# Attention phase: scores and probability tiles issued in quanta of four steps through two cost-balanced queues per row-group pair, with the event times moved to the quantum grid

A Trainium2 kernel in Tile, reviewed for correctness before it was run.

## The reference

~~~python
import numpy as np
import jax
import jax.numpy as jnp
def _softmax(x, axis=-1):
    return jax.nn.softmax(x, axis=axis)
def _gelu(x):
    return jax.nn.gelu(x, approximate=True)
def _silu(x):
    return jax.nn.silu(x)
def _sigmoid(x):
    return jax.nn.sigmoid(x)
def _layernorm(x, axis=-1, eps=1e-05):
    m = jnp.mean(x, axis=axis, keepdims=True)
    v = jnp.var(x, axis=axis, keepdims=True)
    return (x - m) / jnp.sqrt(v + eps)
def _scatter_add(tgt, idx, src, axis=0):
    return tgt.at[idx].add(src)
def _segment_sum(src, seg, n):
    return jax.ops.segment_sum(src, seg, n)
kernel_name = 'mk_seq_postln_d1_jaxref_r8_f50421'
def setup_inputs(seed: int=0):
    np.random.seed(seed)
    _w = jnp.asarray
    def _L0_attn_setup():
        import jax, jax.numpy as jnp
        import numpy as np
        EMB_DIM = 128
        N_HEADS = 16
        HEAD_DIM = EMB_DIM // N_HEADS
        WINDOW = 128
        B, T = (4, 256)
        key = jax.random.key(seed)
        k1, k2, k3 = jax.random.split(key, 3)
        x = jax.random.normal(k1, (B, T, EMB_DIM), dtype=jnp.float32)
        s1 = 1.0 / np.sqrt(EMB_DIM)
        w_qkv = jax.random.uniform(k2, (3 * EMB_DIM, EMB_DIM), jnp.float32, -s1, s1)
        w_out = jax.random.uniform(k3, (EMB_DIM, EMB_DIM), jnp.float32, -s1, s1)
        return {'x': x, 'w_qkv': w_qkv, 'w_out': w_out}
    _L0_attn_in = _L0_attn_setup()
    def _L0_ffn_setup():
        import jax, jax.numpy as jnp
        import numpy as np
        H = 16
        TOP_K = 2
        EPS = 1e-05
        def _layer_norm(x, g, b):
            m = x.mean(-1, keepdims=True)
            v = ((x - m) ** 2).mean(-1, keepdims=True)
            return (x - m) * jax.lax.rsqrt(v + EPS) * g + b
        def _block(x, ln1_g, ln1_b, ln2_g, ln2_b, w_qkv, w_o, w_gate, w1, b1, w2, b2):
            B, S, D = x.shape
            hd = D // H
            h = _layer_norm(x, ln1_g, ln1_b)
            qkv = h @ w_qkv
            q, k, v = jnp.split(qkv, 3, axis=-1)
            q = q.reshape(B, S, H, hd)
            k = k.reshape(B, S, H, hd)
            v = v.reshape(B, S, H, hd)
            scores = jnp.einsum('bqhd,bkhd->bhqk', q, k) * hd ** (-0.5)
            causal = jnp.tril(jnp.ones((S, S), bool))
            scores = jnp.where(causal, scores, jnp.finfo(scores.dtype).min)
            attn = jax.nn.softmax(scores, axis=-1)
            o = jnp.einsum('bhqk,bkhd->bqhd', attn, v).reshape(B, S, D)
            x_resid = x + o @ w_o
            moe_in = _layer_norm(x_resid, ln2_g, ln2_b)
            N = B * S
            xf = moe_in.reshape(N, D)
            probs = jax.nn.softmax(xf @ w_gate, axis=-1)
            top_w, top_i = jax.lax.top_k(probs, TOP_K)
            top_w = top_w / top_w.sum(-1, keepdims=True)
            E = w1.shape[0]
            out = jnp.zeros_like(xf)
            for e in range(E):
                gate_e = jnp.sum(jnp.where(top_i == e, top_w, 0.0), axis=-1)
                he = jax.nn.gelu(xf @ w1[e] + b1[e])
                out = out + gate_e[:, None] * (he @ w2[e] + b2[e])
            return out.reshape(B, S, D) + x_resid
        key = jax.random.key(seed)
        ks = jax.random.split(key, 12)
        B, S, D, F, E = (8, 64, 128, 512, 8)
        inp = {'x': jax.random.normal(ks[0], (B, S, D), jnp.float32), 'ln1_g': jnp.ones((D,), jnp.float32), 'ln1_b': jnp.zeros((D,), jnp.float32), 'ln2_g': jnp.ones((D,), jnp.float32), 'ln2_b': jnp.zeros((D,), jnp.float32), 'w_qkv': jax.random.normal(ks[1], (D, 3 * D), jnp.float32) * D ** (-0.5), 'w_o': jax.random.normal(ks[2], (D, D), jnp.float32) * D ** (-0.5), 'w_gate': jax.random.normal(ks[3], (D, E), jnp.float32) * D ** (-0.5), 'w1': jax.random.normal(ks[4], (E, D, F), jnp.float32) * D ** (-0.5), 'b1': jnp.zeros((E, F), jnp.float32), 'w2': jax.random.normal(ks[5], (E, F, D), jnp.float32) * F ** (-0.5), 'b2': jnp.zeros((E, D), jnp.float32)}
        return inp
    _L0_ffn_in = _L0_ffn_setup()
    _d = {'L0_attn_x': _L0_attn_in['x'], 'L0_attn_w_qkv': _L0_attn_in['w_qkv'], 'L0_attn_w_out': _L0_attn_in['w_out'], 'L0_ffn_ln1_g': _L0_ffn_in['ln1_g'], 'L0_ffn_ln1_b': _L0_ffn_in['ln1_b'], 'L0_ffn_ln2_g': _L0_ffn_in['ln2_g'], 'L0_ffn_ln2_b': _L0_ffn_in['ln2_b'], 'L0_ffn_w_qkv': _L0_ffn_in['w_qkv'], 'L0_ffn_w_o': _L0_ffn_in['w_o'], 'L0_ffn_w_gate': _L0_ffn_in['w_gate'], 'L0_ffn_w1': _L0_ffn_in['w1'], 'L0_ffn_b1': _L0_ffn_in['b1'], 'L0_ffn_w2': _L0_ffn_in['w2'], 'L0_ffn_b2': _L0_ffn_in['b2']}
    _x0 = _d['L0_attn_x']
    _d['L0_attn_x'] = jax.random.normal(jax.random.fold_in(jax.random.key(seed), 1), (8, 512, 128), dtype=_x0.dtype)
    del _x0
    return _d
def reference(L0_attn_x, L0_attn_w_qkv, L0_attn_w_out, L0_ffn_ln1_g, L0_ffn_ln1_b, L0_ffn_ln2_g, L0_ffn_ln2_b, L0_ffn_w_qkv, L0_ffn_w_o, L0_ffn_w_gate, L0_ffn_w1, L0_ffn_b1, L0_ffn_w2, L0_ffn_b2):
    def _L0_attn_ref(x, w_qkv, w_out):
        import jax, jax.numpy as jnp
        import numpy as np
        EMB_DIM = 128
        N_HEADS = 16
        HEAD_DIM = EMB_DIM // N_HEADS
        WINDOW = 128
        B, T = (4, 256)
        Bs, Ts, C = x.shape
        scale = HEAD_DIM ** (-0.5)
        qkv = x @ w_qkv.T
        qkv = qkv.reshape(Bs, Ts, 3, N_HEADS, HEAD_DIM)
        qkv = jnp.transpose(qkv, (2, 0, 3, 1, 4))
        q, k, v = (qkv[0], qkv[1], qkv[2])
        scores = jnp.einsum('bhtd,bhsd->bhts', q, k) * scale
        i = jnp.arange(Ts)[:, None]
        j = jnp.arange(Ts)[None, :]
        allowed = (j <= i) & (j >= i - WINDOW)
        scores = jnp.where(allowed[None, None], scores, -jnp.inf)
        attn = jax.nn.softmax(scores, axis=-1)
        out = jnp.einsum('bhts,bhsd->bhtd', attn, v)
        out = jnp.transpose(out, (0, 2, 1, 3)).reshape(Bs, Ts, C)
        return out @ w_out.T
    def _L0_ffn_ref(x, ln1_g, ln1_b, ln2_g, ln2_b, w_qkv, w_o, w_gate, w1, b1, w2, b2):
        import jax, jax.numpy as jnp
        import numpy as np
        H = 16
        TOP_K = 2
        EPS = 1e-05
        def _layer_norm(x, g, b):
            m = x.mean(-1, keepdims=True)
            v = ((x - m) ** 2).mean(-1, keepdims=True)
            return (x - m) * jax.lax.rsqrt(v + EPS) * g + b
        def _block(x, ln1_g, ln1_b, ln2_g, ln2_b, w_qkv, w_o, w_gate, w1, b1, w2, b2):
            B, S, D = x.shape
            hd = D // H
            h = _layer_norm(x, ln1_g, ln1_b)
            qkv = h @ w_qkv
            q, k, v = jnp.split(qkv, 3, axis=-1)
            q = q.reshape(B, S, H, hd)
            k = k.reshape(B, S, H, hd)
            v = v.reshape(B, S, H, hd)
            scores = jnp.einsum('bqhd,bkhd->bhqk', q, k) * hd ** (-0.5)
            causal = jnp.tril(jnp.ones((S, S), bool))
            scores = jnp.where(causal, scores, jnp.finfo(scores.dtype).min)
            attn = jax.nn.softmax(scores, axis=-1)
            o = jnp.einsum('bhqk,bkhd->bqhd', attn, v).reshape(B, S, D)
            x_resid = x + o @ w_o
            moe_in = _layer_norm(x_resid, ln2_g, ln2_b)
            N = B * S
            xf = moe_in.reshape(N, D)
            probs = jax.nn.softmax(xf @ w_gate, axis=-1)
            top_w, top_i = jax.lax.top_k(probs, TOP_K)
            top_w = top_w / top_w.sum(-1, keepdims=True)
            E = w1.shape[0]
            out = jnp.zeros_like(xf)
            for e in range(E):
                gate_e = jnp.sum(jnp.where(top_i == e, top_w, 0.0), axis=-1)
                he = jax.nn.gelu(xf @ w1[e] + b1[e])
                out = out + gate_e[:, None] * (he @ w2[e] + b2[e])
            return out.reshape(B, S, D) + x_resid
        return _block(x, ln1_g, ln1_b, ln2_g, ln2_b, w_qkv, w_o, w_gate, w1, b1, w2, b2)
    x = L0_attn_x
    x = _layernorm(x + _L0_attn_ref(x, L0_attn_w_qkv, L0_attn_w_out), axis=-1)
    x = _layernorm(x + _L0_ffn_ref(x, L0_ffn_ln1_g, L0_ffn_ln1_b, L0_ffn_ln2_g, L0_ffn_ln2_b, L0_ffn_w_qkv, L0_ffn_w_o, L0_ffn_w_gate, L0_ffn_w1, L0_ffn_b1, L0_ffn_w2, L0_ffn_b2), axis=-1)
    return x
_drawn_inputs = setup_inputs
def setup_inputs(seed=0):
    import zlib
    import numpy as np
    out = dict(_drawn_inputs(seed))
    spreads = {'L0_ffn_ln1_g': (1.0, 0.2),
     'L0_ffn_ln1_b': (0.0, 0.1),
     'L0_ffn_ln2_g': (1.0, 0.2),
     'L0_ffn_ln2_b': (0.0, 0.1),
     'L0_ffn_b1': (0.0, 0.331),
     'L0_ffn_b2': (0.0, 0.1)}
    factors = {}
    for name, (base, spread) in spreads.items():
        noise = np.random.default_rng([zlib.crc32(name.encode()), seed]).standard_normal(out[name].shape)
        drawn = base * np.exp(spread * noise) if base else spread * noise
        out[name] = jnp.asarray(drawn.astype(out[name].dtype))
    for name, factor in factors.items():
        out[name] = (out[name] * factor).astype(out[name].dtype)
    return out
~~~

## The kernel before

This version passed the check below.

~~~python
from collections import deque
from contextlib import ExitStack
import concourse.bass as bass
import concourse.tile as tile
from concourse import mybir
from concourse.masks import make_identity
from concourse._compat import with_exitstack
F32 = mybir.dt.float32
BF16 = mybir.dt.bfloat16
AF = mybir.ActivationFunctionType
ALU = mybir.AluOpType
AX = mybir.AxisListType
PSUM = bass.MemoryType.PSUM
P = 128
B, S, D = 8, 512, 128
NT = S // P
H, HD = 16, 8
R = 4
HP = 32
E, F = 8, 512
NF = F // P
EPS = 1e-5
NEG = -1e30
SCALE = HD ** -0.5
LAG = 16
@with_exitstack
def attn_moe_kernel(
    ctx: ExitStack,
    tc: tile.TileContext,
    x: bass.AP,
    a_w_qkv: bass.AP,
    a_w_out: bass.AP,
    ln1_g: bass.AP,
    ln1_b: bass.AP,
    ln2_g: bass.AP,
    ln2_b: bass.AP,
    f_w_qkv: bass.AP,
    f_w_o: bass.AP,
    w_gate: bass.AP,
    w1: bass.AP,
    b1: bass.AP,
    w2: bass.AP,
    b2: bass.AP,
    out: bass.AP,
):
    nc = tc.nc
    cp = ctx.enter_context(tc.tile_pool(name="const", bufs=1))
    keep = ctx.enter_context(tc.tile_pool(name="keep", bufs=1))
    ps = ctx.enter_context(tc.tile_pool(name="ps", bufs=2, space=PSUM))
    dram = ctx.enter_context(tc.tile_pool(name="dram", bufs=1, space=bass.MemoryType.DRAM))
    def big(name):
        return ps.tile([P, 2, 512], F32, tag="big", name=name, bufs=2)
    def small(name):
        return ps.tile([P, 512], F32, tag="small", name=name, bufs=4)
    ident = cp.tile([P, P], F32, name="ident")
    make_identity(nc, ident)
    masks = cp.tile([P, 2, 4, P], BF16, name="masks")
    eye = cp.tile([P, 4, HP], BF16, name="eye")
    with tc.tile_pool(name="mload", bufs=1) as ml:
        mask_f = ml.tile([P, 2, 4, P], F32, name="mask_f")
        eye_f = ml.tile([P, 4, HP], F32, name="eye_f")
        nc.gpsimd.memset(mask_f, 0.0)
        nc.gpsimd.memset(eye_f, 0.0)
        for r in range(R):
            g = slice(HP * r, HP * (r + 1))
            nc.gpsimd.affine_select(
                out=mask_f[g, 0], in_=mask_f[g, 0], compare_op=ALU.is_ge, fill=NEG,
                base=0, pattern=[[-HP, 4], [1, P]], channel_multiplier=-1,
            )
            nc.gpsimd.affine_select(
                out=mask_f[g, 1], in_=mask_f[g, 1], compare_op=ALU.is_ge, fill=NEG,
                base=0, pattern=[[HP, 4], [-1, P]], channel_multiplier=1,
            )
            nc.gpsimd.affine_select(
                out=eye_f[g], in_=eye_f[g], compare_op=ALU.not_equal, fill=1.0,
                base=0, pattern=[[0, 4], [-1, HP]], channel_multiplier=1,
            )
        nc.vector.tensor_copy(
            masks.rearrange("p a c m -> p (a c m)"), mask_f.rearrange("p a c m -> p (a c m)")
        )
        nc.vector.tensor_copy(eye.rearrange("p a i -> p (a i)"), eye_f.rearrange("p a i -> p (a i)"))
    GT, LT = 0, 1
    kmask = cp.tile([P, 4], F32, name="kmask")
    nc.vector.tensor_reduce(
        out=kmask, in_=ident.rearrange("p (r v d) -> p v r d", r=R, v=4), axis=AX.XY, op=ALU.add
    )
    augp = cp.tile([P, 4], F32, name="augp")
    nc.vector.tensor_reduce(
        out=augp, in_=ident.rearrange("p (r w d) -> p d w r", r=R, w=4)[:, 0], axis=AX.X, op=ALU.add
    )
    aug = cp.tile([P, 4], F32, name="aug")
    nc.vector.tensor_scalar(aug, augp, -1.0, None, ALU.mult)
    def aug_of(v):
        return (v + 2) % 4
    nhalf = cp.tile([P, NT], F32, name="nhalf")
    nc.gpsimd.memset(nhalf, -0.5)
    rev = cp.tile([P, NT, E], F32, name="rev")
    for e in range(E):
        nc.gpsimd.memset(rev[:, :, e], float(E - e))
    NV = E * NF + 4
    rows = cp.tile([NV, P], F32, name="rows")
    nc.scalar.dma_start(rows[0 : E * NF, :], b1.rearrange("e (c p) -> (e c) p", p=P))
    for i, v in enumerate((ln1_g, ln1_b, ln2_g, ln2_b)):
        nc.scalar.dma_start(rows[E * NF + i : E * NF + i + 1, :], v.rearrange("(o p) -> o p", o=1))
    pr = small("prow")
    nc.tensor.transpose(pr[:, 0:NV], rows, ident[0:NV, 0:NV])
    cols = cp.tile([P, NV], F32, name="cols")
    nc.vector.tensor_copy(cols, pr[:, 0:NV])
    b1_sb = cols[:, 0 : E * NF].rearrange("p (e c) -> p e c", c=NF)
    lnp = cols[:, E * NF : NV]
    wg_sb = cp.tile([P, E], F32, name="wg_sb")
    nc.scalar.dma_start(wg_sb, w_gate)
    b2_sb = cp.tile([E, D], F32, name="b2_sb")
    nc.scalar.dma_start(b2_sb, b2)
    w_in = [cp.tile([P, 3, D], F32, name=f"w_in{L}") for L in range(2)]
    wo = [cp.tile([P, D], F32, name=f"wo{L}") for L in range(2)]
    with tc.tile_pool(name="wload", bufs=1) as wl:
        w0 = wl.tile([P, 4, D], F32, name="w0")
        nc.sync.dma_start(w0[:, 0:3, :], a_w_qkv.rearrange("(c p) d -> p c d", p=P))
        nc.sync.dma_start(w0[:, 3, :], a_w_out)
        nc.scalar.dma_start(w_in[1], f_w_qkv.rearrange("d (c o) -> d c o", c=3))
        nc.scalar.dma_start(wo[1], f_w_o)
        pw = small("pw")
        for c in range(4):
            nc.tensor.transpose(pw[:, c * P : (c + 1) * P], w0[:, c, :], ident)
        nc.vector.tensor_copy(w_in[0].rearrange("p c o -> p (c o)"), pw[:, 0 : 3 * P])
        nc.scalar.copy(wo[0], pw[:, 3 * P : 4 * P])
    xsum = keep.tile([P, B, NT, D], F32, name="xsum")
    xfT = keep.tile([P, B, S], F32, name="xfT")
    w1_sb = keep.tile([P, E, F], F32, name="w1_sb")
    gates_d = dram.tile([B, E, S], F32, name="gates_d")
    def layer_norm(pool, src, dst, name, eng):
        st = pool.tile([P, NT, 6], F32, tag="st", name=f"st_{name}", bufs=2)
        mv = pool.tile([P, NT, 2], F32, tag="mv", name=f"mv_{name}", bufs=2)
        rstd = pool.tile([P, NT], F32, tag="rstd", name=f"rstd_{name}", bufs=2)
        for t in range(NT):
            nc.vector.bn_stats(st[:, t, :], src[:, t, :])
        for t in range(NT):
            nc.vector.bn_aggr(mv[:, t, :], st[:, t, :])
        nc.gpsimd.tensor_scalar(rstd, mv[:, :, 1], EPS, None, ALU.add)
        nc.gpsimd.tensor_tensor(rstd, rstd, nhalf, ALU.pow)
        for t in range(NT):
            eng.tensor_scalar(
                dst[:, t, :], src[:, t, :], mv[:, t, 0:1], rstd[:, t : t + 1],
                ALU.subtract, ALU.mult,
            )
    with tc.tile_pool(name="att", bufs=2) as ap, tc.manual_schedule(
        engines={mybir.EngineType.PE}
    ):
        vbuf = []
        for i in range(2):
            t = ap.tile([P, NT, R, 4, HP], F32, name=f"vbuf{i}", bufs=1)
            nc.gpsimd.memset(t, 0.0)
            for v in range(4):
                c = 16 + v % 2
                nc.gpsimd.memset(t[:, :, :, v, c : c + 1], 1.0)
            vbuf.append(t)
        mxbuf, mybuf = [], []
        for vp in range(2):
            t = ap.tile([P, NT, P], F32, name=f"mxbuf{vp}", bufs=1)
            nc.gpsimd.memset(t, 0.0)
            mxbuf.append(t)
            mybuf.append(ap.tile([P, 5, 2 * R], F32, name=f"mybuf{vp}", bufs=1))
        xin, x1, actT, osb, qc, kv = {}, {}, {}, {}, {}, {}
        def load_x(b):
            xin[b] = ap.tile([P, NT, D], F32, tag="xin", name=f"xin{b}", bufs=4)
            nc.sync.dma_start(xin[b], x[b].rearrange("(t p) d -> p t d", p=P))
        def pre(L, b, n):
            if L == 0:
                src = xin[b]
            else:
                src = ap.tile([P, NT, D], F32, tag="xh", name=f"xh{b}")
                layer_norm(ap, x1[b], src, f"a{b}", nc.gpsimd)
                yield 5
            pt = small(f"pt{L}_{b}")
            for t in range(NT):
                nc.tensor.transpose(pt[:, t * P : (t + 1) * P], src[:, t, :], ident)
            a = ap.tile([P, S], F32, tag="actT", name=f"actT{L}_{b}")
            if L == 0:
                nc.scalar.copy(a, pt)
            else:
                nc.scalar.activation(a, pt, AF.Identity, bias=lnp[:, 1:2], scale=lnp[:, 0:1])
            yield 2
            pq, pk = small(f"pq{L}_{b}"), small(f"pk{L}_{b}")
            nc.tensor.matmul(pq, w_in[L][:, 0, :], a, start=True, stop=True)
            nc.tensor.matmul(pk, w_in[L][:, 1, :], a, start=True, stop=True)
            q = ap.tile([P, S], F32, tag="qc", name=f"qc{L}_{b}", bufs=3)
            k = ap.tile([P, 4, S], F32, tag="kv", name=f"kv{L}_{b}", bufs=3)
            nc.scalar.copy(q, pq)
            for v in range(4):
                w = aug_of(v)
                nc.scalar.activation(
                    k[:, v, :], pk, AF.Identity, bias=aug[:, w : w + 1], scale=kmask[:, v : v + 1]
                )
            qc[L, b], kv[L, b], actT[L, b] = q, k, a
        def values(L, b, n):
            pv = small(f"pvp{L}_{b}")
            for t in range(NT):
                nc.tensor.matmul(
                    pv[:, t * P : (t + 1) * P], actT[L, b][:, t * P : (t + 1) * P], w_in[L][:, 2, :],
                    start=True, stop=True,
                )
            vd = vbuf[n % 2].rearrange("p t r v c -> p (t r) v c")
            vs = pv.rearrange("p (u i w d) -> p u i w d", i=2, w=2, d=HD)
            for w in range(2):
                nc.vector.tensor_copy(vd[:, :, w::2, HD * w : HD * (w + 1)], vs[:, :, :, w, :])
            osb[L, b] = ap.tile([P, NT, D], F32, tag="osb", name=f"osb{L}_{b}")
        def project(L, b, resid, dst):
            po = small(f"po{L}_{b}")
            for t in range(NT):
                nc.tensor.transpose(po[:, t * P : (t + 1) * P], osb[L, b][:, t, :], ident)
            oT = ap.tile([P, S], F32, tag="oh", name=f"oT{L}_{b}", bufs=3)
            nc.scalar.copy(oT, po)
            yield 2
            py = small(f"py{L}_{b}")
            for t in range(NT):
                nc.tensor.matmul(
                    py[:, t * P : (t + 1) * P], oT[:, t * P : (t + 1) * P], wo[L],
                    start=True, stop=True,
                )
            nc.vector.tensor_tensor(
                dst.rearrange("p t d -> p (t d)"), py, resid.rearrange("p t d -> p (t d)"), ALU.add
            )
        def post0(b):
            r = ap.tile([P, NT, D], F32, tag="r", name=f"r0_{b}", bufs=1)
            yield from project(0, b, xin[b], r)
            x1[b] = ap.tile([P, NT, D], F32, tag="x1", name=f"x1_{b}", bufs=4)
            layer_norm(ap, r, x1[b], f"o{b}", nc.gpsimd)
        def post1(b):
            r = ap.tile([P, NT, D], F32, tag="r", name=f"r1_{b}", bufs=1)
            yield from project(1, b, x1[b], r)
            nc.gpsimd.tensor_tensor(xsum[:, b], x1[b], r, ALU.add)
            xh = ap.tile([P, NT, D], F32, tag="xh", name=f"xm{b}")
            layer_norm(ap, r, xh, f"m{b}", nc.gpsimd)
            yield 6
            pt = small(f"ptm{b}")
            for t in range(NT):
                nc.tensor.transpose(pt[:, t * P : (t + 1) * P], xh[:, t, :], ident)
            nc.scalar.activation(
                xfT[:, b, :], pt, AF.Identity, bias=lnp[:, 3:4], scale=lnp[:, 2:3]
            )
            yield 2
            yield from gating(b)
        def gating(b):
            def g(nm, w=E):
                return ap.tile([P, NT, w], F32, tag=nm, name=f"{nm}{b}", bufs=1)
            def bc(t):
                return t.to_broadcast([P, NT, E])
            pl = small(f"pl{b}")
            for t in range(NT):
                nc.tensor.matmul(
                    pl[:, t * E : (t + 1) * E], xfT[:, b, t * P : (t + 1) * P], wg_sb,
                    start=True, stop=True,
                )
            lg, pr, mx, sm = g("lg"), g("pr"), g("gmx", 1), g("gsm", 1)
            nc.vector.tensor_copy(lg.rearrange("p t e -> p (t e)"), pl[:, 0 : NT * E])
            nc.vector.tensor_reduce(out=mx, in_=lg, axis=AX.X, op=ALU.max)
            nc.vector.tensor_tensor(lg, lg, bc(mx), ALU.subtract)
            nc.scalar.activation(pr, lg, AF.Exp)
            yield 2
            nc.vector.tensor_reduce(out=sm, in_=pr, axis=AX.X, op=ALU.add)
            nc.vector.reciprocal(sm, sm)
            nc.vector.tensor_tensor(pr, pr, bc(sm), ALU.mult)
            cur, tops, hits = pr, [], []
            for k in range(2):
                m, hit, key = g(f"m{k}", 1), g(f"hit{k}"), g(f"key{k}", 1)
                nc.vector.tensor_reduce(out=m, in_=cur, axis=AX.X, op=ALU.max)
                nc.vector.tensor_tensor(hit, cur, bc(m), ALU.is_equal)
                nc.vector.tensor_tensor(hit, hit, rev, ALU.mult)
                nc.vector.tensor_reduce(out=key, in_=hit, axis=AX.X, op=ALU.max)
                nc.vector.tensor_tensor(hit, hit, bc(key), ALU.is_equal)
                tops.append(m)
                hits.append(hit)
                if k == 0:
                    cur = g("rest")
                    nc.vector.scalar_tensor_tensor(cur, hit, -2.0, pr, ALU.mult, ALU.add)
            nc.vector.tensor_tensor(tops[0], tops[0], tops[1], ALU.add)
            nc.vector.reciprocal(tops[0], tops[0])
            nc.vector.tensor_tensor(hits[0], hits[0], hits[1], ALU.add)
            nc.vector.tensor_tensor(pr, pr, hits[0], ALU.mult)
            nc.vector.tensor_tensor(pr, pr, bc(tops[0]), ALU.mult)
            yield 6
            pg = small(f"pg{b}")
            for t in range(NT):
                nc.tensor.transpose(pg[0:E, t * P : (t + 1) * P], pr[:, t, :], ident)
            gT = ap.tile([E, S], F32, tag="gT", name=f"gT{b}", bufs=1)
            nc.vector.tensor_copy(gT, pg[0:E, :])
            nc.sync.dma_start(gates_d[b], gT)
        OWN = ([(q, q * P, q * P, P) for q in range(NT)], GT, NT)
        def a_tiles(L):
            if L == 0:
                return [OWN, ([(q, (q - 1) * P, (q - 1) * P, P) for q in range(1, NT)], LT, 3)]
            return [
                OWN,
                ([(3, 0, 0, 3 * P), (1, 3 * P, 0, P)], None, 4),
                ([(2, 0, 0, 2 * P)], None, 2),
            ]
        def b_tiles(L):
            if L == 0:
                return [
                    ([(0, 0, 0, 2 * P), (1, 2 * P, P, 2 * P)],
                     [(True, 0, 2), (False, P, 2)]),
                    ([(2, 0, 2 * P, 2 * P), (3, 2 * P, 3 * P, P)],
                     [(True, 0, 2), (False, P, 1)]),
                ]
            return [
                ([(0, 0, 0, 4 * P)], [(True, 0, 1)]),
                ([(1, 0, P, 3 * P)], [(True, 0, 1)]),
                ([(2, 0, 2 * P, 2 * P), (3, 2 * P, 3 * P, P)], [(True, 0, 2)]),
            ]
        def scores(dst, r, lhs, rhs, parts, kind=None, n_mask=0):
            g = slice(HP * r, HP * (r + 1))
            ops = []
            for n, (blk, c0, o0, w) in enumerate(parts):
                ops.append(lambda blk=blk, c0=c0, o0=o0, w=w, n=n: nc.tensor.matmul(
                    dst[:, c0 : c0 + w], lhs[g, blk * P : (blk + 1) * P], rhs[g, o0 : o0 + w],
                    start=(n == 0), stop=(kind is None and n == len(parts) - 1),
                ))
            for c in range(4 if kind is not None else 0):
                ops.append(lambda c=c: nc.tensor.matmul(
                    dst.rearrange("p (n k) -> p n k", k=P)[:, 0:n_mask, HP * c : HP * (c + 1)],
                    masks[g, kind, c, :], eye[g, 0:n_mask, :], start=False, stop=(c == 3),
                ))
            return ops
        class Pair:
            def __init__(self, n, L, b, vp):
                self.L, self.b, self.vp = L, b, vp
                self.name = f"{L}_{b}_{vp}"
                self.vb = vbuf[n % 2]
                self.mx = mxbuf[vp]
                self.my = mybuf[vp]
                self.pt = {}
                nA = len(a_tiles(L))
                self.steps = [(vv, i, pr) for vv in range(2) for i in range(nA) for pr in range(2)]
            def a_ops(self, k):
                vv, i, pr = self.steps[k]
                v = 2 * self.vp + vv
                parts, kind, nb = a_tiles(self.L)[i]
                t = big(f"sa{self.name}_{k}")
                ops = [
                    scores(t[:, j, :], 2 * pr + j, qc[self.L, self.b],
                           kv[self.L, self.b][:, v, :], parts, kind, nb)
                    for j in range(2)
                ]
                def after():
                    u = t.rearrange("p j (n k) -> p j n k", k=P)[:, :, 0:nb, :]
                    if i == 0:
                        c = 8 * aug_of(v)
                        m = self.mx.rearrange("p q (r c) -> p r q c", c=HP)
                        m = m[:, 2 * pr : 2 * pr + 2, :, c]
                    else:
                        m = self.my.rearrange("p n (r c) -> p r n c", c=2)
                        if i == 1:
                            m = m[:, 2 * pr : 2 * pr + 2, 0:nb, vv]
                        else:
                            m = m[:, 2 * pr : 2 * pr + 2, 4, vv]
                            u = t[:, :, 0 : 2 * P]
                    nc.vector.tensor_reduce(out=m, in_=u, axis=AX.X, op=ALU.max)
                return ops, after
            def b_ops(self, k):
                vv, i, pr = self.steps[k]
                pr = 1 - pr
                v = 2 * self.vp + vv
                parts, masked = b_tiles(self.L)[i]
                w = parts[-1][1] + parts[-1][3]
                if (vv, i) not in self.pt:
                    self.pt[vv, i] = ap.tile(
                        [P, R, w], F32, tag=f"p{i}_{w}", name=f"p{self.name}_{vv}_{i}",
                        bufs=3 if i < 2 else 2,
                    )
                pt = self.pt[vv, i]
                ts = [small(f"sb{self.name}_{k}_{j}") for j in range(2)]
                ops = [
                    scores(ts[j], 2 * pr + j, kv[self.L, self.b][:, v, :], self.qm, parts)
                    for j in range(2)
                ]
                def after():
                    for j in range(2):
                        nc.scalar.activation(
                            pt[:, 2 * pr + j, :], ts[j][:, 0:w], AF.Exp, scale=SCALE
                        )
                    if pr == 0:
                        for own, c0, n in masked:
                            if n == 2 and w == 4 * P:
                                o = pt.rearrange("p r (n k) -> p (r n) k", k=2 * P)
                                views = [o[:, :, c0 : c0 + P]]
                            else:
                                views = [pt[:, :, c : c + P] for c in range(c0, w, 2 * P)[:n]]
                            s = 1 if own else -1
                            for o in views:
                                nc.gpsimd.affine_select(
                                    out=o, in_=o, compare_op=ALU.is_ge, fill=0.0, base=0,
                                    pattern=[[0, o.shape[1]], [s, P]], channel_multiplier=-s,
                                )
                return ops, after
            def b_max(self):
                a = 8 * aug_of(2 * self.vp)
                mx = self.mx.rearrange("p q (r c e) -> p q r c e", r=R, c=4)
                mx = mx[:, :, :, a // 8 : a // 8 + 2, 0]
                my = self.my.rearrange("p n (r c) -> p n r c", c=2)
                if self.L == 0:
                    nc.vector.tensor_tensor(mx[:, 1:NT], mx[:, 1:NT], my[:, 0:3], ALU.max)
                else:
                    nc.vector.tensor_tensor(mx[:, 1:3], mx[:, 1:3], my[:, 3:5], ALU.max)
                    for n in range(3):
                        nc.vector.tensor_tensor(mx[:, 3], mx[:, 3], my[:, n], ALU.max)
            def b_prep(self):
                pm = small(f"pm{self.name}")
                for q in range(NT):
                    nc.tensor.transpose(pm[:, q * P : (q + 1) * P], self.mx[:, q, :], ident)
                self.qm = ap.tile([P, S], F32, tag="qm", name=f"qm{self.name}")
                nc.vector.tensor_tensor(self.qm, pm, qc[self.L, self.b], ALU.add)
            def c(self, vv):
                v = 2 * self.vp + vv
                if vv == 0:
                    self.po = small(f"pc{self.name}")
                for i, (parts, _) in enumerate(b_tiles(self.L)):
                    for n, (kb, c0, q0, w) in enumerate(parts):
                        first = vv == 0 and i == 0 and n == 0
                        last = vv == 1 and kb == NT - 1
                        split = self.L == 0 and vv == 0 and kb > 0 and w > P
                        for o in (0, P) if split else (0,):
                            m = P if split else w
                            for r in range(R):
                                nc.tensor.matmul(
                                    self.po[HP * r : HP * (r + 1), q0 + o : q0 + o + m],
                                    self.vb[:, kb, r, v, :],
                                    self.pt[vv, i][:, r, c0 + o : c0 + o + m],
                                    start=first, stop=last,
                                )
                if vv == 1:
                    self.oT = ap.tile([P, S], F32, tag="oh", name=f"oh{self.name}", bufs=3)
                    nc.scalar.copy(self.oT, self.po)
                    self.pt = None
            def d(self):
                tr = small(f"tr{self.name}")
                for q in range(NT):
                    nc.tensor.transpose(
                        tr[:, q * P : (q + 1) * P], self.oT[:, q * P : (q + 1) * P], ident
                    )
                u = tr.rearrange("p (u c) -> p u c", c=HP)
                rs = ap.tile([P, NT * R, 2, 1], F32, tag="rs", name=f"rs{self.name}")
                nc.vector.reciprocal(rs[:, :, :, 0], u[:, :, 16:18])
                o = osb[self.L, self.b].rearrange("p q (r v d) -> p (q r) v d", r=R, v=4)
                nc.vector.tensor_tensor(
                    o[:, :, 2 * self.vp : 2 * self.vp + 2, :],
                    u[:, :, 0:16].rearrange("p u (v d) -> p u v d", v=2),
                    rs.to_broadcast([P, NT * R, 2, HD]), ALU.mult,
                )
        sets = [(0, b) for b in range(4)]
        for b in range(B):
            if 0 < b and b + 3 < B:
                sets.append((0, b + 3))
            sets.append((1, b))
        pairs, events = [], {}
        def at(t, f):
            events.setdefault(t, []).append(f)
        def run(gen):
            def go(t):
                try:
                    at(t + next(gen), go)
                except StopIteration:
                    pass
            return go
        atiles, t = [], 0
        for n, (L, b) in enumerate(sets):
            n_tiles = len(a_tiles(L)) * 4
            if n > 0:
                at(max(t - 13, 0), run(pre(L, b, n)))
            if L == 0 and n > 0:
                at(max(t - 40, 0), lambda _, b=b: load_x(b))
            at(t + 5, lambda _, n=n, L=L, b=b: values(L, b, n))
            for vp in range(2):
                p = Pair(n, L, b, vp)
                pairs.append(p)
                atiles += [(p, k) for k in range(n_tiles)]
                t += n_tiles
                at(t, lambda _, p=p: p.b_max())
                at(t + 3, lambda _, p=p: p.b_prep())
                at(t + LAG + 1, lambda _, p=p: p.c(0))
                at(t + LAG + 3, lambda _, p=p: p.c(1))
                at(t + LAG + 5, lambda _, p=p: p.d())
                if vp == 1:
                    at(t + LAG + 7, run((post0, post1)[L](b)))
        at(20, lambda _: nc.sync.dma_start(w1_sb, w1.rearrange("e d f -> d e f")))
        load_x(0)
        for _ in pre(*sets[0], 0):
            pass
        T = len(atiles)
        t = 0
        while t < T + LAG or any(k >= t for k in events):
            for f in events.pop(t, []):
                f(t)
            lists, afters = [], []
            if t < T:
                p, k = atiles[t]
                o, f = p.a_ops(k)
                lists += o
                afters.append(f)
            if 0 <= t - LAG < T:
                p, k = atiles[t - LAG]
                o, f = p.b_ops(k)
                lists += o
                afters.append(f)
            lists = [deque(o) for o in lists]
            while any(lists):
                for o in lists:
                    if o:
                        o.popleft()()
            for f in afters:
                f()
            t += 1
    with tc.tile_pool(name="moe", bufs=2) as mp:
        w2_sb = mp.tile([P, E, NF, D], F32, name="w2_sb", bufs=1)
        nc.sync.dma_start(w2_sb, w2.rearrange("e (c p) d -> p e c d", p=P))
        def load_gates(b):
            gT = mp.tile([E, S], F32, tag="gTl", name=f"gTl{b}")
            nc.sync.dma_start(gT, gates_d[b])
            gb = mp.tile([P, E * S], F32, tag="gb", name=f"gb{b}")
            nc.sync.dma_start(
                gb, gates_d[b].rearrange("e s -> (e s)").partition_broadcast(P)
            )
            return gT, gb
        def hidden(b, e):
            hT = mp.tile([P, NF, S], F32, tag="hT", name=f"hT{b}_{e}", bufs=3)
            for c2 in range(NF // 2):
                t = big(f"h{b}_{e}_{c2}")
                for j in range(2):
                    c = 2 * c2 + j
                    nc.tensor.matmul(
                        t[:, j, :], w1_sb[:, e, c * P : (c + 1) * P], xfT[:, b, :],
                        start=True, stop=True,
                    )
                for j in range(2):
                    c = 2 * c2 + j
                    nc.scalar.activation(
                        hT[:, c, :], t[:, j, :], AF.Gelu_apprx_tanh, bias=b1_sb[:, e, c : c + 1], scale=1.0
                    )
            return hT
        gates = {0: load_gates(0)}
        hTs = {(0, 0): hidden(0, 0)}
        acc = None
        for b in range(B):
            if b + 1 < B:
                gates[b + 1] = load_gates(b + 1)
            gT, gb = gates.pop(b)
            acc = mp.tile([P, S], F32, tag="acc", name=f"acc{b}")
            pb = small(f"pb{b}")
            nc.tensor.matmul(pb, b2_sb, gT, start=True, stop=True)
            nc.scalar.copy(acc, pb)
            for e in range(E):
                nxt = (b, e + 1) if e + 1 < E else (b + 1, 0)
                if nxt[0] < B:
                    hTs[nxt] = hidden(*nxt)
                hT = hTs.pop((b, e))
                py = small(f"pe{b}_{e}")
                for c in range(NF):
                    nc.tensor.matmul(
                        py, w2_sb[:, e, c, :], hT[:, c, :], start=(c == 0), stop=(c == NF - 1)
                    )
                tmp = mp.tile([P, S], F32, tag="tmp", name=f"tmp{b}_{e}")
                nc.vector.tensor_tensor(tmp, py, gb[:, e * S : (e + 1) * S], ALU.mult)
                nc.gpsimd.tensor_tensor(acc, acc, tmp, ALU.add)
            pt = small(f"pf{b}")
            for t in range(NT):
                nc.tensor.transpose(pt[:, t * P : (t + 1) * P], acc[:, t * P : (t + 1) * P], ident)
            r = mp.tile([P, NT, D], F32, tag="rf", name=f"rf{b}")
            nc.vector.tensor_tensor(
                r.rearrange("p t d -> p (t d)"), pt, xsum[:, b].rearrange("p t d -> p (t d)"), ALU.add
            )
            y = mp.tile([P, NT, D], F32, tag="y", name=f"y{b}")
            layer_norm(mp, r, y, f"f{b}", nc.vector)
            nc.sync.dma_start(out[b].rearrange("(t p) d -> p t d", p=P), y)
_INS = [
    'L0_attn_x', 'L0_attn_w_qkv', 'L0_attn_w_out', 'L0_ffn_ln1_g', 'L0_ffn_ln1_b',
    'L0_ffn_ln2_g', 'L0_ffn_ln2_b', 'L0_ffn_w_qkv', 'L0_ffn_w_o', 'L0_ffn_w_gate',
    'L0_ffn_w1', 'L0_ffn_b1', 'L0_ffn_w2', 'L0_ffn_b2',
]
_OUTS = [((8, 512, 128), 'float32')]
def kernel(**inputs):
    import numpy as _np
    import concourse.bacc as _bacc
    import concourse.tile as _tile
    from concourse import mybir as _mybir
    from concourse.bass_utils import run_bass_kernel_spmd as _run
    nc = _bacc.Bacc("TRN2", target_bir_lowering=False, num_devices=1)
    arrays, args = {}, []
    for name in _INS:
        a = _np.ascontiguousarray(inputs[name])
        arrays[f"in_{name}_dram"] = a
        args.append(nc.dram_tensor(f"in_{name}_dram", a.shape, _mybir.dt.from_np(a.dtype), kind="ExternalInput").ap())
    for i, (shape, dtype) in enumerate(_OUTS):
        dt = _mybir.dt.from_np(_np.dtype(dtype))
        args.append(nc.dram_tensor(f"out_{i}_dram", shape, dt, kind="ExternalOutput").ap())
    with _tile.TileContext(nc) as tc:
        attn_moe_kernel(tc, *args)
    r = _run(nc, [arrays], core_ids=[0])
    got = tuple(r.results[0][f"out_{i}_dram"] for i in range(len(_OUTS)))
    return got[0]
~~~

## The change

The TensorE stream of the attention phase is regrouped so that matmuls on row groups 0–1 and on row groups 2–3 stay evenly mixed. Each quantum of four steps fills two queues, one per pair of row groups, from the A tiles (row maxima) and the lagged B tiles (exponentials). The queues are merged by accumulated matmul cost, so neighbouring instructions tend to use different parts of the array. Side work such as projections, transposes and value products runs only at quantum boundaries, with its offsets re-tuned to multiples of four.

~~~diff
--- before.py
+++ after.py
@@ -22,8 +22,9 @@
 EPS = 1e-5
 NEG = -1e30
 SCALE = HD ** -0.5
 LAG = 16
+QUANT = 4
 @with_exitstack
 def attn_moe_kernel(
     ctx: ExitStack,
     tc: tile.TileContext,
@@ -311,17 +312,17 @@
         def scores(dst, r, lhs, rhs, parts, kind=None, n_mask=0):
             g = slice(HP * r, HP * (r + 1))
             ops = []
             for n, (blk, c0, o0, w) in enumerate(parts):
-                ops.append(lambda blk=blk, c0=c0, o0=o0, w=w, n=n: nc.tensor.matmul(
+                ops.append((4 * w, lambda blk=blk, c0=c0, o0=o0, w=w, n=n: nc.tensor.matmul(
                     dst[:, c0 : c0 + w], lhs[g, blk * P : (blk + 1) * P], rhs[g, o0 : o0 + w],
                     start=(n == 0), stop=(kind is None and n == len(parts) - 1),
-                ))
+                )))
             for c in range(4 if kind is not None else 0):
-                ops.append(lambda c=c: nc.tensor.matmul(
+                ops.append((n_mask * HP, lambda c=c: nc.tensor.matmul(
                     dst.rearrange("p (n k) -> p n k", k=P)[:, 0:n_mask, HP * c : HP * (c + 1)],
                     masks[g, kind, c, :], eye[g, 0:n_mask, :], start=False, stop=(c == 3),
-                ))
+                )))
             return ops
         class Pair:
             def __init__(self, n, L, b, vp):
                 self.L, self.b, self.vp = L, b, vp
@@ -453,9 +454,9 @@
                 sets.append((0, b + 3))
             sets.append((1, b))
         pairs, events = [], {}
         def at(t, f):
-            events.setdefault(t, []).append(f)
+            events.setdefault(-(-t // QUANT) * QUANT, []).append(f)
         def run(gen):
             def go(t):
                 try:
                     at(t + next(gen), go)
@@ -465,52 +466,48 @@
         atiles, t = [], 0
         for n, (L, b) in enumerate(sets):
             n_tiles = len(a_tiles(L)) * 4
             if n > 0:
-                at(max(t - 13, 0), run(pre(L, b, n)))
+                at(max(t - 12, 0), run(pre(L, b, n)))
             if L == 0 and n > 0:
                 at(max(t - 40, 0), lambda _, b=b: load_x(b))
-            at(t + 5, lambda _, n=n, L=L, b=b: values(L, b, n))
+            at(t + 4, lambda _, n=n, L=L, b=b: values(L, b, n))
             for vp in range(2):
                 p = Pair(n, L, b, vp)
                 pairs.append(p)
                 atiles += [(p, k) for k in range(n_tiles)]
                 t += n_tiles
                 at(t, lambda _, p=p: p.b_max())
-                at(t + 3, lambda _, p=p: p.b_prep())
-                at(t + LAG + 1, lambda _, p=p: p.c(0))
-                at(t + LAG + 3, lambda _, p=p: p.c(1))
-                at(t + LAG + 5, lambda _, p=p: p.d())
+                at(t + 4, lambda _, p=p: p.b_prep())
+                at(t + LAG - n_tiles // 2 + 4, lambda _, p=p: p.c(0))
+                at(t + LAG + 4, lambda _, p=p: p.c(1))
+                at(t + LAG + 8, lambda _, p=p: p.d())
                 if vp == 1:
-                    at(t + LAG + 7, run((post0, post1)[L](b)))
+                    at(t + LAG + 12, run((post0, post1)[L](b)))
         at(20, lambda _: nc.sync.dma_start(w1_sb, w1.rearrange("e d f -> d e f")))
         load_x(0)
         for _ in pre(*sets[0], 0):
             pass
         T = len(atiles)
-        t = 0
-        while t < T + LAG or any(k >= t for k in events):
+        for t in range(0, T + LAG + 64, QUANT):
             for f in events.pop(t, []):
                 f(t)
-            lists, afters = [], []
-            if t < T:
-                p, k = atiles[t]
-                o, f = p.a_ops(k)
-                lists += o
-                afters.append(f)
-            if 0 <= t - LAG < T:
-                p, k = atiles[t - LAG]
-                o, f = p.b_ops(k)
-                lists += o
-                afters.append(f)
-            lists = [deque(o) for o in lists]
-            while any(lists):
-                for o in lists:
-                    if o:
-                        o.popleft()()
-            for f in afters:
+            queues, far = [deque(), deque()], [0, 0]
+            for s in range(t, t + QUANT):
+                for tiles, s0 in ((0, s), (1, s - LAG)):
+                    if 0 <= s0 < T:
+                        p, k = atiles[s0]
+                        ops, after = (p.b_ops if tiles else p.a_ops)(k)
+                        q = queues[(k % 2) ^ tiles]
+                        for two in zip(*ops):
+                            q.extend(two)
+                        q.append((0, after))
+            while any(queues):
+                i = 0 if queues[0] and (far[0] <= far[1] or not queues[1]) else 1
+                cost, f = queues[i].popleft()
                 f()
-            t += 1
+                far[i] += cost
+        assert not events
     with tc.tile_pool(name="moe", bufs=2) as mp:
         w2_sb = mp.tile([P, E, NF, D], F32, name="w2_sb", bufs=1)
         nc.sync.dma_start(w2_sb, w2.rearrange("e (c p) d -> p e c d", p=P))
         def load_gates(b):
~~~

## The check

The check is the build for the chip, then a run in the instruction-level simulator with its race detector on. The run must end, and the outputs must be finite and agree with the reference within bounds. The ways it can end:

A. it passes
B. a data race: two accesses to the same memory (SBUF, PSUM or DRAM) that nothing orders, a PSUM bank conflict among them
C. a semaphore race: a wait that different increments can meet, or an increment or clear that is not ordered with a wait and can change what the wait sees
D. deadlock or hang: instructions wait on each other for ever, whether the build finds the cycle, the simulator stops, or the run times out
E. NaN or inf turns up in an output or on the way
F. wrong values: finite, but they differ from the reference by more than the check allows
G. a read of memory that was never written or still holds another tile's data, or an access out of bounds
H. the build refuses the kernel: no space, an operand or instruction that the hardware rules do not allow, or a check of the builder such as low-precision accumulation
I. the chip stops the program with an error

## The review, before the run

TensorE is under `manual_schedule`, so its program order is exactly the merge order. An item is issued by its start cost in its queue, and ties go to queue 0 (`far[0] <= far[1]`).

**PSUM slots.**
- `big` has 2 slots. Queue 0 holds a0, then a2; queue 1 holds a1, then a3. At most two are open in TensorE order. Safe.
- `small` has 4 slots. `po` stays open from `c(0)` at t+LAG to `c(1)` at t+LAG+4, which leaves 3 during the quantum where the next pair's B steps 0–3 run.
- Layer 1 B steps 0–3 use one matmul per tile, so each tile closes as it opens. Safe.
- Layer 0 against A costs 5120/5120/3840/3840: b0 ends at 4096 and b1 starts at 5120. b1 ends at 9216, where b2 starts. Safe.
- Layer 0 against layer 1 step 8 (4096/4096/2048/2048) is the tightest case. b3's first tile opens at 10240 while `po` and both b2 tiles are open, making four. Both b2 tiles get their last matmul (10240, 10752) before b3's second tile opens at 11264. No deadlock.

**Reused SBUF buffers.**
- `vbuf`: `values(n)` can land on the same event time as `c(1)` of set n-2. That `c(1)` was inserted first, so it is traced first.
- `p0_512` and `p1_384` (3 slots) and `p2_384` (2 slots): `c(0)` and `c(1)` precede, in TensorE order, the B steps that need their slots.
- `mxbuf`: `b_prep` at t+4 precedes the next user of the same `vp`. For 12-step pairs `qm` is ready at the event just before B starts.
- `x1`, `xin`, `kv`, `actT`, `osb`: lifetimes fit their slots.

**Events.** The last chain is post1 at 348, then 352, 360, 364, 368, 376. The loop runs to 396, so `assert not events` holds. The last stage of a layer 1 `pre` lands at t, before quantum t.

**Order of the `after` callbacks.** This is the least trustworthy place. Two B steps fill one `pt` tile. The even step writes rows 2–3 (`pr = 1 - pr`) and the odd step writes rows 0–1. Only the odd step (`if pr == 0`) runs `affine_select`, in place on `pt[:, :, c : c + P]`, which covers all four rows. The even callback must therefore be traced first.

The old loop gave that order step by step. Now the even step sits in queue 1 and the odd step in queue 0, and nothing but cost orders them.

While A tiles exist, queue 0 carries a0 (at least 2048) ahead of b1. The even callback falls at B0 and the odd one at A0+B1, so the order is right. The second half of the quantum works the same way through a2.

A tiles end at T = 320 but B runs to step 335. At t = 320 the steps are k = 8..11 of pair (1,7), vp 0:
- Queue 0: k=9 with 1536, 1536, `after9`, then k=11.
- Queue 1: k=8 with 1536, 1536, `after8`, then k=10.

The merge issues 9.0, 8.0, 9.1, 8.1. Both counters are then 3072, and the tie picks queue 0, so `after9` is called. Queue 0 then issues k=11's first matmul, and only afterwards does `after8` run.

So `affine_select` on `[:, :, 0:128]` reads rows 2–3 of a new `p1_384` tile before any `Exp` has written them. Those bytes belong to an earlier tile in that slot. Tile derives its dependencies from trace order, so it makes the `Exp` of rows 2–3 wait for the select instead of correcting the order.

If the read were tolerated, those rows would then be overwritten unmasked, and batch 7 would be wrong. The same inversion repeats at t = 324, 328 and 332.

Nothing before this point should stop the build, so the stale read should be the first failure.

**Numerics.** Formulas, masks and accumulation flags are unchanged.

Chances: A 4%, B 1%, C 1%, D 6%, E 3%, F 9%, G 74%, H 1%, I 1%.
Forecast: G.

## The result

The version read memory that it had not written, or went out of bounds.

~~~text
RuntimeError: Attempt to read data for sbuf tensor p1_7_0_1_1_9846 (id: 536) accessed memory that's potentially conflicting with
  - p1_6_1_0_1_9361 (line 368, id: 506)
~~~

## The repair

A later version passed the same check. Against the failing version:

~~~diff
--- before.py
+++ after.py
@@ -330,7 +330,7 @@
                 self.vb = vbuf[n % 2]
                 self.mx = mxbuf[vp]
                 self.my = mybuf[vp]
-                self.pt = {}
+                self.pt, self.halves = {}, {}
                 nA = len(a_tiles(L))
                 self.steps = [(vv, i, pr) for vv in range(2) for i in range(nA) for pr in range(2)]
             def a_ops(self, k):
@@ -380,7 +380,8 @@
                         nc.scalar.activation(
                             pt[:, 2 * pr + j, :], ts[j][:, 0:w], AF.Exp, scale=SCALE
                         )
-                    if pr == 0:
+                    self.halves[vv, i] = self.halves.get((vv, i), 0) + 1
+                    if self.halves[vv, i] == 2:
                         for own, c0, n in masked:
                             if n == 2 and w == 4 * P:
                                 o = pt.rearrange("p r (n k) -> p (r n) k", k=2 * P)
~~~

## Which parts matter

Each of these was run through the same check:

- only the part of the repair at lines 333 to 333 (from `self.pt = {}`) of the failing version: read memory that it had not written, or went out of bounds, as before

## Why

**The fault.** A probability tile `pt` is filled by two B steps. Because of `pr = 1 - pr`, the even step writes rows 2–3 with `Exp` and the odd step writes rows 0–1. Only the odd step passes `if pr == 0:`. There `affine_select` runs in place on `pt[:, :, c : c + P]`, which covers all four rows. The code is right only if the even step's callback is traced first.

The old loop called the callbacks one step at a time, so that order held. The changed loop puts them in separate queues with `q = queues[(k % 2) ^ tiles]`. For B steps, even `k` goes to queue 1 and odd `k` to queue 0. `q.append((0, after))` gives a callback no cost, and `far[0] <= far[1]` gives ties to queue 0.

While A tiles remain, an A tile in queue 0 delays the odd callback past the even one. A layer 0 set has 16 A steps and a layer 1 set has 24, so T = 8·16 + 8·24 = 320. With `LAG = 16`, the quanta at 320, 324, 328 and 332 hold B steps only.

At t = 320 the B steps are 304..307. The pair (1,7) with vp 0 owns steps 296..307, so these are its k = 8..11. Both k = 8 and k = 9 have `vv = 1`, `i = 1` and two matmuls of cost 4·384 = 1536. The merge runs as follows:

1. Step 9's first matmul, then step 8's first: 1536 each.
2. Step 9's second, then step 8's second: 3072 each.
3. The tie picks queue 0, so step 9's callback runs: `Exp` on rows 0–1, then the select over four rows.
4. The tie picks queue 0 again: step 11's first matmul.
5. Only now does step 8's callback write rows 2–3.

**The message.** `p1_7_0_1_1` decodes as L = 1, b = 7, vp = 0, vv = 1, i = 1, which is exactly this tile. Its tag `p1_384` has three slots. The tiles of that tag run `p1_6_1_0_1`, `p1_6_1_1_1`, `p1_7_0_0_1`, `p1_7_0_1_1`, so the fourth takes the first one's slot. The select therefore reads rows 2–3 while they still hold `p1_6_1_0_1`, the tile that the tool names. Line 368 is the `ap.tile(` call in `b_ops`.

**The repair.** `self.halves[vv, i] == 2` lets whichever callback comes second issue the select. The select is then traced after both pairs of `Exp` writes, and Tile orders it behind them. This cures the fault: the mask again acts on complete data in either queue order. The views never depended on `pr`, so nothing else has to change.

The line `self.pt, self.halves = {}, {}` adds nothing but the counter. Run alone it failed as before. The increment and the new condition do the work, and they need that line to exist. They were not run without it. No line of the repair is unrelated.

**Not settled.** The tool stops at one read. By the same arithmetic, steps 10 and 11 and the three later quanta invert too, but no run shows those tiles separately.

## On a chip

Yes, by the code and by Tile's rule that dependencies follow the traced order, though no chip run is shown. The select would act on old bytes in rows 2–3 and the later `Exp` would overwrite them, so those rows of the affected layer 1 tiles of batch 7 would keep unmasked future keys and give wrong values without an error.

## The review in hindsight

The review was right in both letter and cause. The deciding step was to ask what ordered the two callbacks of one tile once they sat in different queues: "nothing but cost orders them". It then looked for a quantum where the costs tie. Counting T = 320 against a B stream that runs to loop step 335 exposed the tail without A tiles, and the merge of k = 8 and k = 9 gave the inversion. The tool's `p1_7_0_1_1` is the tile that this trace reached.

One small omission remains. The review lists repeats at t = 324, 328 and 332, but steps 10 and 11 of the t = 320 quantum invert as well. Their costs of 1024, 1024, 512 and 512 bring both queues to 6144, and the tie again favours queue 0.

## What to carry to other kernels

When a loop is regrouped into several queues, list every pair of callbacks that relied on the old step order, above all one that reads a whole tile after another has filled part of it. Work the merge out by hand in the drain at the end, where one kind of work has run out, and at ties: an order that holds in steady state only because of cost can invert there. Issue the consumer by counting the parts already traced, as the passing repair does, instead of by naming the part expected last; the count orders only the trace, and the waits still have to come from Tile. Tile builds its waits from the traced order, so it cannot mend a consumer traced too early.
